# A change to a kernel

A Trainium2 kernel in raw Bass. Each change is traced through the code before it is run; then its result is given, and at the end why.

## The inputs

The reference program's inputs, by name, type and shape:

~~~text
x: float32 [64, 32, 512]
itok_B_0_7: int32 [64]
itok_B_2182_4065: int32 [64]
itok_Bx16_0_63: int32 [64, 16]
itok_B_207_1644: int32 [64]
_lenS: int32 [64]
L0_cond_W_sess: float32 [8, 32, 64]
L0_cond_b_sess: float32 [8, 64]
L0_cond_W2: float32 [64, 32]
L0_cond_b2: float32 [32]
L0_ffn_W: float32 [512, 512]
L0_ffn_b: float32 [512]
L0_ffn_Wq: float32 [256, 512]
L0_ffn_Wk: float32 [256, 512]
L0_ffn_A: float32 [8, 16, 512]
L0_ffn_Bm: float32 [8, 512, 16]
L1_cond_Wq: float32 [4096, 512]
L1_cond_Wk: float32 [1024, 512]
L1_cond_Wv: float32 [1024, 512]
L1_cond_Wo: float32 [512, 4096]
L1_cond_q_norm_w: float32 [128]
L1_cond_k_norm_w: float32 [128]
L1_cond_k_cache: float32 [64, 32, 8, 128]
L1_cond_v_cache: float32 [64, 32, 8, 128]
L1_ffn_weight: float32 [512, 512]
L1_ffn_bias: float32 [512]
L1_ffn_gate_w: float32 [8, 512]
L1_ffn_in_channel_scale: float32 [8, 512]
L1_ffn_out_channel_scale: float32 [8, 512]
~~~

## The kernel

This version passes the check below. Parts that the changes do not touch are left out, as marked.

~~~python
import math
from contextlib import ExitStack
import numpy as np
import concourse.bass as bass
from concourse import mybir
F32 = mybir.dt.float32
F32R = mybir.dt.float32r
I32 = mybir.dt.int32
ALU = mybir.AluOpType
ACT = mybir.ActivationFunctionType
AX = mybir.AxisListType
P = 128
B, S, D = 64, 32, 512
BT = P // S
NT = B // BT
# ... lines 16 to 18 left out
HQ, HK, HD = 32, 8, 128
REP = HQ // HK
# ... lines 21 to 26 left out
WO_PIECE = 4
# ... lines 28 to 32 left out
def started(turn):
    return not (isinstance(turn, int) and turn == 0)
def split3(pe, out, lhs, rhs, start, stop):
    pe.matmul(out, lhs[0], rhs[0], start=start, stop=False)
    pe.matmul(out, lhs[0], rhs[1], start=False, stop=False)
    return pe.matmul(out, lhs[1], rhs[0], start=False, stop=stop)
def tables(nc, t, d):
    with ExitStack() as ctx:
        def sb(name, shape, dt=F32):
            return ctx.enter_context(nc.sbuf_tensor(name, shape, dt))
        def sem(name):
            return ctx.enter_context(nc.semaphore(name))
        ids_i = sb("ids_i", [P, B], I32)
        counts_i = sb("counts_i", [P, B], I32)
        table_i = sb("table_i", [P, B * NPP], I32)
        frames_i = sb("frames_i", [P, B], I32)
        cached_i = sb("cached_i", [P, B], I32)
        chan_i = sb("chan_i", [P, 1], I32)
        time_i = sb("time_i", [P, DC], I32)
        key_i = sb("key_i", [P, L], I32)
        slots = sb("slots", [P, BT])
        chan_f = sb("chan_f", [P, 1])
        ids_f = sb("ids_f", [P, B])
        id_f = sb("id_f", [P, NT])
        count_f = sb("count_f", [P, NT])
        seen = sb("seen", [P, NT])
        frames_f = sb("frames_f", [P, B])
        time_f = sb("time_f", [P, DC])
        start_f = sb("start_f", [P, NT])
        pages_f = sb("pages_f", [P, B, G4])
        ids_in = sem("c_ids_in")
        loaded = sem("c_loaded")
# ... lines 65 to 71 stand in the diff
        @block.sync
        def _(sp):
            def everywhere(dst, src):
                return sp.dma_start(dst[:], src.rearrange("(o n) -> o n", o=1).to_broadcast([dst.shape[0], src.shape[0]]))
            everywhere(ids_i, d["ids"]).then_inc(ids_in, 16)
            for dst, src in ((counts_i, d["counts"]), (table_i, d["table"]), (frames_i, d["frames"]),
                             (cached_i, d["cached"])):
                n_loads[0] += 1
                everywhere(dst, src).then_inc(loaded, 16)
            sp.wait_ge(zeroed, 1)
            for i in range(2):
                sp.dma_start(t["bs"][:, i, :], d["b_sess"]).then_inc(t["small_in"], 16)
                sp.dma_start(t["w2"][i * HID:(i + 1) * HID, i * S:(i + 1) * S], d["w2"]).then_inc(t["small_in"], 16)
            for dst, src in ((t["b2"], d["b2"]), (t["freq"], d["freq"]), (t["qw"], d["qw"]), (t["kw"], d["kw"]),
                             (t["bias0"], d["b0"])):
                everywhere(dst, src).then_inc(t["small_in"], 16)
        @block.vector
        def _(dve):
            done = [0]
            def then(ins):
                done[0] += 1
                ins.then_inc(step, 1)
                dve.wait_ge(step, done[0])
            def of_tile(dst, src):
                for j in range(BT):
                    rows = slice(j * S, (j + 1) * S)
                    ins = nc.vector.tensor_copy(dst[rows, :], src[rows, :].rearrange("p (t j) -> p t j", j=BT)[:, :, j])
                return ins
            dve.wait_ge(made, 5)
            dve.wait_ge(ids_in, 16)
            then(nc.vector.tensor_copy(ids_f[:], ids_i[:]))
            then(nc.vector.tensor_copy(chan_f[:], chan_i[:]))
            then(nc.vector.tensor_scalar(t["onehot"][:], ids_f[0:8, :], chan_f[0:8, 0:1], None, ALU.is_equal))
            then(nc.vector.tensor_scalar(chan_i[:], chan_i[:], S - 1, None, ALU.bitwise_and))
            then(nc.vector.tensor_copy(chan_f[:], chan_i[:]))
# ... lines 107 to 113 stand in the diff
            dve.wait_ge(slots_made, BT)
            then(nc.vector.tensor_tensor(t["seen4"][:], slots[:].unsqueeze(1).to_broadcast([P, NT, BT]),
                                         seen[:].unsqueeze(2).to_broadcast([P, NT, BT]), ALU.mult))
            then(nc.vector.tensor_copy(time_f[:], time_i[:]))
            then(nc.vector.tensor_copy(frames_f[:], frames_i[:]))
            for c in range(DC):
                then(nc.vector.tensor_scalar(t["tmask"][:, c, :], frames_f[:], time_f[:, c:c + 1], None, ALU.is_gt))
            then(of_tile(start_f, cached_i))
            then(nc.vector.tensor_scalar(t["pos"][:], start_f[:], chan_f[:, 0:1], None, ALU.add))
            then(nc.vector.tensor_copy(t["cached"][:], cached_i[:]))
            then(nc.vector.tensor_copy(t["key_no"][:], key_i[:]))
            for j in range(G4):
                rows = slice(j * S, (j + 1) * S)
                then(nc.vector.tensor_copy(pages_f[rows, :, :],
                                           table_i[rows, :].rearrange("p (b c j) -> p b c j", j=G4, b=B)[:, :, :, j]))
            then(nc.vector.tensor_scalar(pages_f[:], pages_f[:], float(PSIZE), chan_f[:, 0:1], ALU.mult, ALU.add))
            then(nc.vector.tensor_copy(t["vrows"][:], pages_f[:]))
        @block.gpsimd
        def _(pool):
            nc.gpsimd.memset(t["w2"][:], 0.0).then_inc(zeroed, 1)
            nc.gpsimd.iota(chan_i[:], pattern=[[0, 1]], base=0, channel_multiplier=1).then_inc(made, 1)
            nc.gpsimd.iota(time_i[:], pattern=[[P, DC]], base=0, channel_multiplier=1).then_inc(made, 1)
            nc.gpsimd.iota(key_i[:], pattern=[[1, L]], base=0, channel_multiplier=0).then_inc(made, 1)
            nc.gpsimd.memset(t["ident"][:], 0.0).then_inc(made, 1)
            nc.gpsimd.memset(slots[:], 0.0).then_inc(made, 1)
            pool.wait_ge(made, 5)
            for j in range(BT):
                nc.gpsimd.memset(slots[j * S:(j + 1) * S, j:j + 1], 1.0).then_inc(slots_made, 1)
# ... lines 142 to 152 stand in the diff
    with eng.Fori(1, NT // 2 - 1) as pair:
        for u in range(2):
            body(pair * 2 + u, u, pair)
    for u in range(2):
        body(NT - 2 + u, u, NT // 2 - 1)
def below(tile, n):
    return isinstance(tile, int) and tile < n
def among_last(tile, n):
    return isinstance(tile, int) and tile >= NT - n
def sessions(nc, t, d):
    with ExitStack() as ctx:
        def sb(name, shape, dt=F32):
            return ctx.enter_context(nc.sbuf_tensor(name, shape, dt))
        def ps(name, shape):
            return ctx.enter_context(nc.psum_tensor(name, shape, F32))
        def sem(name):
            return ctx.enter_context(nc.semaphore(name))
        xt = [sb(f"s_xt{i}", [P, D]) for i in range(2)]
        wcur = [sb(f"wcur{i}", [P, BT, HID]) for i in range(2)]
        hid = [[sb(f"hid{i}_{k}", [P, D]) for k in range(2)] for i in range(2)]
        bsel = sb("bsel", [P, NT * 2])
        angle, turn = t["cosq"][:, :, 0:HD // 2], t["cosq"][:, :, HD // 2:HD]
        ypre = sb("ypre", [P, DC, BT, S])
        psH = [[ps(f"psH{i}_{k}", [P, D]) for k in range(2)] for i in range(2)]
# ... lines 177 to 182 stand in the diff
        hid_mm = sem("s_hid_mm")
        hid_ready = sem("s_hid_ready")
        y_mm = sem("s_y_mm")
        ypre_ready = sem("s_ypre_ready")
        yT_ready = sem("s_yT_ready")
        angle_step = sem("s_angle_step")
        block = ctx.enter_context(nc.Block())
        @block.sync
        def _(sp):
            def load(tile, u):
                if not below(tile, 2):
                    sp.wait_ge(hid_mm, tile - 1)
                sp.dma_start(xt[u][:], d["x"][bass.ds(tile * P, P), :]).then_inc(x_in[u], 16)
            for u in range(2):
                load(u, u)
            sp.dma_start(t["w0"][:], d["w0"]).then_inc(t["weights_in"], 16)
            sp.dma_start(t["wqk"][:, :, 0, :], d["wq0"]).then_inc(t["weights_in"], 16)
            sp.dma_start(t["wqk"][:, :, 1, :], d["wk0"]).then_inc(t["weights_in"], 16)
            sp.dma_start(t["wa"][:], d["wa"]).then_inc(t["weights_in"], 16)
            sp.dma_start(t["bm"][:], d["bm"]).then_inc(t["weights_in"], 16)
            with sp.Fori(1, NT // 2) as pair:
                for u in range(2):
# ... lines 205 to 210 stand in the diff
                ins.then_inc(angle_step, 1)
                pool.wait_ge(angle_step, done[0])
            part = t["part"]
            pool.wait_ge(t["small_in"], 16 * t["smalls"])
            then(nc.gpsimd.tensor_tensor(angle, t["pos"][:].unsqueeze(2).to_broadcast([P, NT, HD // 2]),
                                         t["freq"][:].unsqueeze(1).to_broadcast([P, NT, HD // 2]), ALU.mult))
            for quarter, out in ((0.0, t["sin"]), (0.25, t["cos"])):
                then(nc.gpsimd.tensor_scalar(turn, angle, 1 / (2 * math.pi), quarter, ALU.mult, ALU.add))
                then(nc.gpsimd.tensor_scalar(turn, turn, ROUND, -ROUND, ALU.add, ALU.add))
                for n, pi2 in enumerate((PI2_A, PI2_B, PI2_C)):
                    then(nc.gpsimd.tensor_scalar(part[:], turn, -pi2, None, ALU.mult))
                    then(nc.gpsimd.tensor_tensor(out[:], part[:], angle if n == 0 else out[:], ALU.add))
                then(nc.gpsimd.tensor_scalar(out[:], out[:], quarter * 2 * math.pi, 3.1415925, ALU.add, ALU.min))
                then(nc.gpsimd.tensor_scalar(out[:], out[:], -3.1415925, None, ALU.max))
        @block.tensor
        def _(pe):
            def hidden(tile, u, turn):
                pe.wait_ge(x_in[u], 16 * (turn + 1))
                pe.wait_ge(wcur_ready, tile + 1)
                if not below(tile, 2):
                    pe.wait_ge(hid_ready, tile - 1)
                for k in range(2):
                    mm = pe.matmul(psH[u][k][:], wcur[u][:, 2 * k:2 * k + 2, :].rearrange("p j h -> p (j h)"), xt[u][:],
                                   start=True, stop=True)
                mm.then_inc(hid_mm, 1)
            def body(tile, u, turn):
                if not among_last(tile, 1):
                    hidden(tile + 1, 1 - u, turn + u)
                pe.wait_ge(hid_ready, tile + 1)
                if not below(tile, 2):
                    pe.wait_ge(ypre_ready, tile - 1)
                for c in range(DC):
                    for k in range(2):
                        mm = pe.matmul(psY[u][:, c, 2 * k:2 * k + 2, :], hid[u][k][:, c * P:(c + 1) * P], t["w2"][:],
                                       start=True, stop=True)
                mm.then_inc(y_mm, 1)
            pe.wait_ge(t["small_in"], 16 * t["smalls"])
            pe.matmul(psB[:], t["bs"][:].rearrange("s i h -> s (i h)"), t["onehot"][:], start=True, stop=True)\
                .then_inc(bias_mm, 1)
            hidden(0, 0, 0)
            pairs(pe, body)
        @block.scalar
        def _(act):
            def body(tile, u, turn):
                act.wait_ge(hid_mm, tile + 1)
                if not below(tile, 2):
                    act.wait_ge(y_mm, tile - 1)
                for k in range(2):
                    ins = nc.scalar.activation(hid[u][k][:], psH[u][k][:], ACT.Gelu,
                                               bias=bsel[:, bass.ds(tile * 2 + k, 1)])
                ins.then_inc(hid_ready, 1)
            act.wait_ge(bias_ready, 2)
            pairs(act, body)
        @block.vector
        def _(dve):
# ... lines 266 to 272 stand in the diff
                                        .to_broadcast([P, BT, HID]), ALU.mult).then_inc(wcur_ready, 1)
            def body(tile, u, turn):
                if not among_last(tile, 2):
                    weights(tile + 2, u)
                dve.wait_ge(y_mm, tile + 1)
                nc.vector.tensor_tensor(ypre[:], psY[u][:],
                                        t["b2"][:].unsqueeze(1).unsqueeze(1).to_broadcast([P, DC, BT, S]),
                                        ALU.add).then_inc(ypre_ready, 1)
                dve.wait_ge(ypre_ready, tile + 1)
                nc.vector.tensor_tensor(t["yT"][:, :, bass.ds(tile * P, P)].rearrange("p c (b s) -> p c b s", s=S), ypre[:],
                                        t["tmask"][:, :, bass.ds(tile * BT, BT)].unsqueeze(3)
                                        .to_broadcast([P, DC, BT, S]), ALU.mult).then_inc(yT_ready, 1)
                dve.wait_ge(yT_ready, tile + 1)
            dve.wait_ge(bias_mm, 1)
            for i in range(2):
                half = slice(i * HID, (i + 1) * HID)
                nc.vector.tensor_copy(bsel[half, :], psB[half, :].rearrange("p (n i) -> p n i", i=2)[:, :, i])\
                    .then_inc(bias_ready, 1)
            for u in range(2):
                weights(u, u)
            pairs(dve, body)
def layer0(nc, t, d):
    with ExitStack() as ctx:
        def sb(name, shape, dt=F32):
            return ctx.enter_context(nc.sbuf_tensor(name, shape, dt))
        def ps(name, shape):
            return ctx.enter_context(nc.psum_tensor(name, shape, F32))
        def sem(name):
            return ctx.enter_context(nc.semaphore(name))
        xt = [sb(f"xt{i}", [P, D]) for i in range(2)]
        x1 = [sb(f"x1_{i}", [P, D]) for i in range(2)]
        yt = [sb(f"yt{i}", [P, DC, P]) for i in range(2)]
        kk = sb("kk", [P, NE * DK])
        prod = sb("prod", [P, NE * DK])
        sc = sb("sc", [P, NE])
        negm = sb("negm", [P, 1])
        ex = sb("ex", [P, NE])
        tot = sb("tot", [P, 1])
        rtot = sb("rtot", [P, 1])
        wn = sb("wn", [P, NE])
        wh = sb("wh", [P, NE, RANK])
        whT = sb("whT", [P, P])
        psR = [ps(f"psR{i}", [P, D]) for i in range(2)]
        psQK = ps("psQK", [P, 2, NE * DK])
        psA = ps("psA", [P, NE, RANK])
        psT = ps("psT", [P, P])
        psX = ps("psX", [P, DC, P])
        x_in = [sem(f"l0_x_in{i}") for i in range(2)]
        x1_out = [sem(f"l0_x1_out{i}") for i in range(2)]
        yt_ready = sem("l0_yt_ready")
        qk_mm = sem("l0_qk_mm")
# ... lines 324 to 341 left out
        block = ctx.enter_context(nc.Block())
        @block.sync
        def _(sp):
            def load(tile, u):
                if not below(tile, 2):
                    sp.wait_ge(xb_ready, tile - 1)
                sp.dma_start(xt[u][:], d["x"][bass.ds(tile * P, P), :]).then_inc(x_in[u], 16)
            def body(tile, u, turn):
# ... lines 350 to 352 left out
                sp.dma_start(d["x1"][bass.ds(tile * P, P), :], x1[u][:]).then_inc(x1_out[u], 16)
# ... lines 354 to 361 left out
        def _(pool):
            done = [0]
            def then(ins):
                done[0] += 1
                ins.then_inc(table_step, 1)
                pool.wait_ge(table_step, done[0])
# ... lines 368 to 378 left out
        def _(pe):
# ... lines 380 to 386 left out
            def body(tile, u, turn):
# ... lines 388 to 409 left out
        def _(act):
            def tile_sources(tile, u):
                if not below(tile, 2):
                    act.wait_ge(sum_mm, tile - 1)
                nc.scalar.activation(yt[u][:], t["yT"][:, :, bass.ds(tile * P, P)], ACT.Copy).then_inc(yt_ready, 1)
            def high(tile):
                act.wait_ge(xT_mm, tile + 1)
                nc.scalar.activation(t["xThi"][:, :, bass.ds(tile * P, P)], psX[:], ACT.Copy).then_inc(hi_ready, 1)
            def body(tile, u, turn):
# ... lines 419 to 434 left out
        def _(dve):
            def low(tile):
                dve.wait_ge(hi_ready, tile + 1)
                nc.vector.tensor_tensor(t["xTlo"][:, :, bass.ds(tile * P, P)], psX[:],
                                        t["xThi"][:, :, bass.ds(tile * P, P)].bitcast(F32),
                                        ALU.subtract).then_inc(lo_ready, 1)
            def residual(tile, u, turn):
                dve.wait_ge(x_in[u], 16 * (turn + 1))
                if not below(tile, 2):
                    dve.wait_ge(x1_out[u], 16 * turn)
                    dve.wait_ge(xT_mm, tile - 1)
                nc.vector.tensor_tensor(x1[u][:], xt[u][:], t["bias0"][:], ALU.add).then_inc(xb_ready, 1)
            def body(tile, u, turn):
# ... lines 448 to 460 left out
                residual(tile, u, turn)
# ... lines 462 to 468 left out
def projections(nc, t, d):
    NQ, NKC = HQ * HD // D, HK * HD // D
    NG = NQ + 2 * NKC
    U = 4
    with ExitStack() as ctx:
        def sb(name, shape, dt=F32):
            return ctx.enter_context(nc.sbuf_tensor(name, shape, dt))
        def ps(name, shape):
            return ctx.enter_context(nc.psum_tensor(name, shape, F32))
        def sem(name):
            return ctx.enter_context(nc.semaphore(name))
# ... lines 480 to 507 left out
        block = ctx.enter_context(nc.Block())
        NN = (NQ + NKC) * NT
        def is_first(n, count):
            return isinstance(n, int) and n < count
        @block.sync
        def _(sp):
            def load(g, w):
                sp.dma_start(wraw[w][:], d["wqkv"][bass.ds(g, 1), :, :, :].rearrange("a p c n -> (a p) c n"))\
                    .then_inc(w_in[w], 16)
            def chunk(g, w, store):
                if not (isinstance(g, int) and g >= NG - 2):
                    sp.wait_ge(wlo_ready, g * DC + DC)
                    load(g + 2, w)
                with sp.Fori(0, NT // 2) as pair:
                    for u in range(2):
                        sp.wait_ge(stage_ready, g * NT + pair * 2 + u + 1)
                        store(g, pair * 2 + u, u)
            def queries(g, tile, u):
                dst = d["qT"].rearrange("(t j) p (g n) -> t g p j n", j=BT, g=NQ)
                sp.dma_start(dst[bass.ds(tile, 1), bass.ds(g, 1), :, :, :].rearrange("a b p j n -> (a b p) j n"),
                             stage[u][:].rearrange("p j h s -> p j (h s)")).then_inc(stored[u], 16)
            def keys(g, tile, u):
                dst = d["kTn"].rearrange("(t j) p (g n) -> t g p j n", j=BT, g=NKC)
                sp.dma_start(dst[bass.ds(tile, 1), bass.ds(g - NQ, 1), :, :, :].rearrange("a b p j n -> (a b p) j n"),
                             stage[u][:].rearrange("p j h s -> p j (h s)")).then_inc(stored[u], 16)
            def values(g, tile, u):
                sp.dma_start(d["vn"][bass.ds(tile * P, P), (g - NQ - NKC) * D:(g - NQ - NKC + 1) * D],
                             stage[u][:].rearrange("p j h s -> p (j h s)")).then_inc(stored[u], 16)
            with sp.Fori(0, NQ // 2) as pair:
                for w in range(2):
# ... lines 538 to 551 stand in the diff
        def _(pool):
            nc.gpsimd.memset(eps[:], EPS).then_inc(eps_ready, 1)
            def body(turn, u):
                n = turn * U + u
                pool.wait_ge(parts_ready, n + 1)
                nc.gpsimd.tensor_tensor(straight[u % 2][:], straight[u % 2][:], crossed[u % 2][:], ALU.add)\
                    .then_inc(sum_ready, 1)
                if started(turn):
                    pool.wait_ge(heads_mm, n - 3)
                pool.wait_ge(sum_ready, n + 1)
                nc.gpsimd.tensor_tensor(turned[u][:], straight[u % 2][:],
                                        rstd[:, u, :].unsqueeze(2).to_broadcast([P, G4, HD]), ALU.mult)\
                    .then_inc(turned_ready, 1)
            for u in range(U):
                body(0, u)
            with pool.Fori(1, NN // U) as turn:
                for u in range(U):
                    body(turn, u)
            for c in range(L // P):
                nc.gpsimd.indirect_dma_start(t["vst0"][:, c, :], None, d["v"],
                                             bass.IndirectOffsetOnAxis(t["vrows"][:, 0, c:c + 1], 0))\
                    .then_inc(t["v_in0"], 16)
        @block.tensor
        def _(pe):
            def transposes(m, i):
                pe.wait_ge(turned_ready, m + 1)
                if not is_first(m, 2):
                    pe.wait_ge(stage_ready, m - 1)
                for h in range(G4):
# ... lines 581 to 583 left out
            def chunk(g, w, heads):
                if not is_first(g, 1):
                    pe.wait_ge(wlo_ready, g * DC + DC)
                for tile in range(NT):
                    n = g * NT + tile
                    if heads and not is_first(n, U):
                        pe.wait_ge(parts_ready, n - 3)
                    if not heads:
                        pe.wait_ge(stage_ready, n - 3)
                    cols = slice(tile * P, (tile + 1) * P)
                    for c in range(DC):
                        if is_first(n, 1):
                            pe.wait_ge(wlo_ready, c + 1)
                        mm = split3(pe, psP[tile % U][:].rearrange("p h n -> p (h n)"),
                                    (t["xThi"][:, c, cols], t["xTlo"][:, c, cols]),
                                    (whi[w][:, c, :], wlo[w][:, c, :]), c == 0, c == DC - 1)
                    mm.then_inc(proj_mm, 1)
                    if heads and not is_first(n, 2):
                        transposes(n - 2, tile + 2)
            for w in range(2):
                chunk(w, w, True)
            with pe.Fori(1, (NQ + NKC) // 2) as pair:
                for w in range(2):
                    chunk(pair * 2 + w, w, True)
            for i in range(2):
                transposes(NN - 2 + i, U - 2 + i)
            for w in range(2):
                chunk(NQ + NKC + w, w, False)
        @block.scalar
        def _(act):
            def weights(g, w, turn):
                act.wait_ge(w_in[w], 16 * (turn + 1))
                if started(turn):
                    act.wait_ge(proj_mm, (g - 1) * NT)
                for c in range(DC):
                    nc.scalar.activation(whi[w][:, c, :], wraw[w][:, c, :], ACT.Copy).then_inc(whi_ready, 1)
            def norms(turn, u):
                n = turn * U + u
# ... lines 622 to 629 left out
            def copy_out(turn, u):
                m = turn * U + u - 2
                act.wait_ge(heads_mm, m + 1)
                if not is_first(m, 2):
                    act.wait_ge(stored[u % 2], 16 * (2 * turn + (u - 2) // 2))
                nc.scalar.activation(stage[u % 2][:].rearrange("p j h s -> p h j s"), psTr[u % 2][:], ACT.Copy)\
                    .then_inc(stage_ready, 1)
            def chunk(g, w, turn0, peel):
                weights(g + 1, 1 - w, turn0 + w)
                if peel:
                    for u in range(U):
                        norms(0, u)
                        if u >= 2:
                            copy_out(0, u)
                with act.Fori(1 if peel else 0, NT // U) as k:
                    for u in range(U):
                        norms(g * (NT // U) + k, u)
                        copy_out(g * (NT // U) + k, u)
            act.wait_ge(eps_ready, 1)
            weights(0, 0, 0)
            chunk(0, 0, 0, True)
            chunk(1, 1, 0, False)
            with act.Fori(1, (NQ + NKC) // 2) as pair:
                for w in range(2):
                    chunk(pair * 2 + w, w, pair, False)
            for u in range(2):
                copy_out(NN // U, u)
            weights(NG - 1, 1, NG // 2 - 1)
            with act.Fori(NN // U, NG * NT // U) as turn:
                for u in range(U):
                    n = turn * U + u
                    act.wait_ge(proj_mm, n + 1)
                    act.wait_ge(stored[u % 2], 16 * (2 * turn + u // 2))
# ... lines 663 to 666 left out
        def _(dve):
            def weights(g, w):
                for c in range(DC):
                    dve.wait_ge(whi_ready, g * DC + c + 1)
                    nc.vector.tensor_tensor(wlo[w][:, c, :], wraw[w][:, c, :], whi[w][:, c, :].bitcast(F32),
                                            ALU.subtract).then_inc(wlo_ready, 1)
            def norms(turn, u, tile, cos, sin):
                n = turn * U + u
# ... lines 675 to 679 left out
                c = cos[:, bass.ds(tile, 1), :].to_broadcast([P, G4, HD])
                s = sin[:, bass.ds(tile, 1), :].to_broadcast([P, G4, HD])
# ... lines 682 to 685 left out
            def chunk(g, w, cos, sin, peel=False):
                weights(g + 1, 1 - w)
                if peel:
                    for u in range(U):
                        norms(0, u, u, cos, sin)
                with dve.Fori(1 if peel else 0, NT // U) as k:
                    for u in range(U):
                        norms(g * (NT // U) + k, u, k * U + u, cos, sin)
            weights(0, 0)
            chunk(0, 0, t["cosq"], t["sinq"], True)
            chunk(1, 1, t["cosq"], t["sinq"])
            with dve.Fori(1, NQ // 2) as pair:
                for w in range(2):
                    chunk(pair * 2 + w, w, t["cosq"], t["sinq"])
            for w in range(2):
                chunk(NQ + w, w, t["cosk"], t["sink"])
            weights(NG - 1, 1)
def attention(nc, t, d):
    ROWS = REP * S
    NH = HK
# ... lines 706 to 715 left out
    with ExitStack() as ctx:
        def sb(name, shape, dt=F32):
            return ctx.enter_context(nc.sbuf_tensor(name, shape, dt))
        def ps(name, shape):
            return ctx.enter_context(nc.psum_tensor(name, shape, F32))
        def sem(name):
            return ctx.enter_context(nc.semaphore(name))
# ... lines 723 to 767 left out
        block = ctx.enter_context(nc.Block())
# ... lines 769 to 776 left out
        def _(sp):
# ... lines 778 to 780 left out
            def batch(g, j, early=False):
                b, i = g * BT + j, j % 2
                if not early:
                    sp.reg_add(used, used, NH)
                    sp.wait_ge(zeroed, 1)
                    sp.wait_ge(klo_ready, used)
                if not zero(b):
                    sp.load(pages, d["table"].rearrange("(o n) -> o n", o=1)[:, bass.ds(b * NPP, NPP)])
                    for k in range(NPP):
                        page = sp.snap(pages[k], min_val=0, max_val=PAGES - 1)
                        sp.dma_start(kst[i][:, k, :, :].rearrange("p h n -> p (h n)"),
                                     d["kT"][bass.ds(page, 1), :, :].rearrange("a p n -> (a p) n")).then_inc(k_in[i], 16)
                sp.dma_start(kst[i][:, NPP, :, :].rearrange("p h n -> p (h n)"),
                             d["kTn"][bass.ds(b, 1), :, :].rearrange("a p n -> (a p) n")).then_inc(k_in[i], 16)
                if not early:
                    sp.wait_ge(qlo_ready, b - 1)
                sp.dma_start(qst[i][:], d["qT"][bass.ds(b, 1), :, :].rearrange("a p n -> (a p) n")).then_inc(q_in[i], 16)
            def new_values(g, j):
                b = g * BT + j
                if not zero(b):
                    sp.wait_ge(pv_mm, b * NH)
                src = d["vn"].rearrange("(b s) (q h n) -> h b s q n", s=S, q=HK // G4, h=G4)
                for h in range(G4):
                    sp.dma_start(vnew[h * S:(h + 1) * S, :, h, :],
                                 src[h, bass.ds(b, 1), :, :, :].rearrange("a s q n -> (a s) q n")).then_inc(vnew_in, 16)
            batch(0, 0, True)
            batch(0, 1, True)
            sp.wait_ge(zeroed, 1)
            new_values(0, 0)
            batch(0, 2)
# ... lines 811 to 825 stand in the diff
            copied = pool.alloc_register("copied")
            pool.reg_mov(copied, 0)
            def values(g, j, early=False):
                b, i = g * BT + j, j % 2
                if not early:
                    pool.wait_ge(pv_mm, b * NH - NH)
                nc.gpsimd.tensor_copy(rows[i][:], t["vrows"][:, bass.ds(b, 1), :].rearrange("p a c -> p (a c)"))\
                    .then_inc(rows_ready, 1)
                pool.reg_add(copied, copied, 1)
                pool.wait_ge(zeroed, 1)
                pool.wait_ge(rows_ready, copied)
                gather(i, 0)
            def gather(i, c):
                nc.gpsimd.indirect_dma_start(vst[i][:, c, :], None, d["v"],
                                             bass.IndirectOffsetOnAxis(rows[i][:, c:c + 1], 0)).then_inc(v_in[i], 16)
            def low(g, l):
                m, i, h = g * STEPS + l, l // NH % 2, l % NH
                pool.wait_ge(khi_ready, m + 1)
                nc.gpsimd.tensor_tensor(klo[:, h, :].rearrange("p (k n) -> p k n", n=PSIZE), kst[i][:, :, h, :],
                                        khi[:, h, :].rearrange("p (k n) -> p k n", n=PSIZE).bitcast(F32), ALU.subtract)\
                    .then_inc(klo_ready, 1)
            for l in range(SPLIT):
                low(0, l)
            values(0, 1, True)
            for c in range(1, CH):
                gather(1, c)
            def group(g, last):
                for l in range(STEPS):
                    if l + SPLIT < STEPS or not last:
                        low(g, l + SPLIT)
                    if (l // NH + 1 < BT or not last) and not zero(g * STEPS + l, NH):
                        if l % NH == 0:
                            values(g, l // NH + 1)
# ... lines 859 to 862 left out
        def _(pe):
            def scores(g, l):
# ... lines 865 to 872 left out
                qs = slice(h * ROWS, (h + 1) * ROWS)
                for k in range(2):
                    ks = slice(k * HW, (k + 1) * HW)
# ... lines 876 to 878 left out
            def transposes(g, l, last=False):
# ... lines 880 to 886 left out
                if l % G4 == G4 - 1:
                    pe.wait_ge(s_ready, m + 1 if last and l == STEPS - 1 else m + 3)
                    first = l % NH - G4 + 1
                    pe.transpose(psN, pn_sb[:, first:first + G4, :].rearrange("p h s -> p (h s)"),
                                 t["ident"][:]).then_inc(pTn_mm, 1)
            def products(g, l):
                m, i, h = g * STEPS + l, l // NH % 2, l % NH
                quad = g * QUADS + l // G4
                turn = g * (BT // 2) + l // NH // 2 + 1
                out = psO[l // G4 % 2]
                if h == 0:
                    pe.wait_ge(v_in[i], 16 * CH * turn)
# ... lines 899 to 925 left out
        def _(act):
# ... lines 927 to 978 left out
            def send(g, q):
# ... lines 980 to 984 left out
                act.dma_start(dst[bass.ds(tile, 1), :, q // 2 % BT, i, :].rearrange("a p n -> (a p) n"), oT[i][:])\
# ... lines 986 to 991 left out
        def _(dve):
            def queries(g, j):
# ... lines 994 to 998 left out
                nc.vector.tensor_scalar(mask[i][:, 0:L], t["key_no"][:],
                                        t["cached"][:, bass.ds(b, 1)], MASKED, ALU.is_ge, ALU.mult).then_inc(mask_ready, 1)
# ... lines 1001 to 1055 left out
def output_ffn(nc, t, d):
    PARTS = 4
    HP = HQ // PARTS
    HR = HQ // 2
    WR = WO_PIECE
    with ExitStack() as ctx:
        def sb(name, shape, dt=F32):
            return ctx.enter_context(nc.sbuf_tensor(name, shape, dt))
        def ps(name, shape):
            return ctx.enter_context(nc.psum_tensor(name, shape, F32))
        def sem(name):
            return ctx.enter_context(nc.semaphore(name))
        wohi = sb("wohi", [P, HQ, D], F32R)
        place = [t["wo_first_at"], nc.sbuf_base]
        wo = [t["wo_first"], sb("wo_second", [P, HQ // 2, D])]
        wolo = [nc.alloc_sbuf_tensor_at(f"wolo{i}", [P, HQ // 2, D], F32R, offset=place[i]) for i in range(2)]
        raw = [sb(f"raw{i}", [P, HR * P]) for i in range(2)]
        oThi = sb("oThi", [P, HQ, P], F32R)
        oTlo = sb("oTlo", [P, HQ, P], F32R)
# ... lines 1075 to 1125 left out
        block = ctx.enter_context(nc.Block())
        NW = HQ // WR
        NH2 = NW // 2
        def piece(k):
            i, at = k // NH2, slice(k % NH2 * WR, (k % NH2 + 1) * WR)
            return [w[:, part, :].rearrange("p h n -> p (h n)")
                    for w, part in ((wo[i], at), (wohi, slice(k * WR, (k + 1) * WR)), (wolo[i], at))]
# ... lines 1133 to 1141 left out
        def _(sp):
            def raw_heads(tile, i):
                src = d["oT"].rearrange("(t j) p (q n) -> t q p j n", j=BT, q=2)
                sp.dma_start(raw[i][:].rearrange("p (j n) -> p j n", j=BT),
                             src[bass.ds(tile, 1), i, :, :, :].rearrange("a p j n -> (a p) j n")).then_inc(raw_in[i], 16)
            for i in range(2):
                raw_heads(0, i)
            for k in range(NH2, NW):
                sp.dma_start(piece(k)[0], d["wo"][:, k * WR:(k + 1) * WR, :].rearrange("p h n -> p (h n)"))\
# ... lines 1151 to 1162 left out
            def body(tile, u):
# ... lines 1164 to 1170 left out
                else:
                    sp.wait_ge(fin_ready, tile)
                    sp.dma_start(d["out"][bass.ds((tile - 1) * P, P), :], att[:]).then_inc(fin_out, 16)
                sp.dma_start(x1b[:], d["x1"][bass.ds(tile * P, P), :]).then_inc(x1_in, 16)
# ... lines 1175 to 1196 left out
        def _(pe):
            def product(tile, u, k):
# ... lines 1199 to 1204 left out
                for h in (2 * k, 2 * k + 1):
                    mm = split3(pe, psW[u][:], (oThi[:, h, :], oTlo[:, h, :]),
                                (wohi[:, h, :], wolo[h // HR][:, h % HR, :]), h == 0, h == HQ - 1)
# ... lines 1208 to 1257 left out
        def _(act):
            def weights(k):
                if k < NH2:
                    act.wait_ge(t["wo_first_in"], 16 * NH2)
                else:
                    act.wait_ge(wo_in[k - NH2], 16)
                src, high_part, _ = piece(k)
                nc.scalar.activation(high_part, src, ACT.Copy).then_inc(wo_high, 1)
# ... lines 1266 to 1304 left out
            for q in range(PARTS):
                high(0, 0, q)
                for k in range(q * NW // PARTS, (q + 1) * NW // PARTS):
                    weights(k)
# ... lines 1309 to 1324 left out
        def _(dve):
            def weights(k):
                dve.wait_ge(wo_high, k + 1)
                src, high_part, low_part = piece(k)
                nc.vector.tensor_tensor(low_part, src, high_part.bitcast(F32), ALU.subtract).then_inc(wo_low, 1)
            def low(tile, q):
# ... lines 1331 to 1333 left out
                for j in range(BT):
                    at = (slice(None), slice(q * HP, (q + 1) * HP), slice(j * S, (j + 1) * S))
                    ins = nc.vector.tensor_tensor(oTlo[at], src[:, j, :, :], oThi[at].bitcast(F32), ALU.subtract)
                ins.then_inc(oT_low, 1)
            for q in range(PARTS):
                low(0, q)
                for k in range(q * NW // PARTS, (q + 1) * NW // PARTS):
                    weights(k)
# ... lines 1342 to 1383 left out
def adaln_ffn_program(nc, d):
    with ExitStack() as ctx:
        def sb(name, shape, dt=F32):
            return ctx.enter_context(nc.sbuf_tensor(name, shape, dt))
# ... lines 1388 to 1393 left out
        far = ctx.enter_context(ExitStack())
        with ExitStack() as early:
            def sbe(name, shape, dt=F32):
                return early.enter_context(nc.sbuf_tensor(name, shape, dt))
            t["xThi"] = sbe("xThi", [P, DC, B * S], F32R)
            t["xTlo"] = sbe("xTlo", [P, DC, B * S], F32R)
            for name in ("cosq", "sinq", "cosk", "sink"):
                t[name] = sbe(name, [P, NT, HD])
            t["wraw"] = [sbe(f"wraw{i}", [P, DC, D]) for i in range(2)]
            t["wraw_in"] = [early.enter_context(nc.semaphore(f"wraw_in{i}")) for i in range(2)]
            with ExitStack() as first:
                def sbf(name, shape, dt=F32):
                    return first.enter_context(nc.sbuf_tensor(name, shape, dt))
                t["w2"] = sbf("w2", [P, 2 * S])
                t["b2"] = sbf("b2", [P, S])
                t["bs"] = sbf("bs", [8, 2, HID])
                t["bias0"] = sbf("bias0", [P, D])
                t["freq"] = sbf("freq", [P, HD // 2])
                t["qw"] = sbf("qw", [P, HD])
                t["kw"] = sbf("kw", [P, HD])
                t["onehot"] = sbf("onehot", [8, B])
                t["wrows"] = sbf("wrows", [P, NT], I32)
                t["wsel"] = sbf("wsel", [P, NT, HID])
                t["seen4"] = sbf("seen4", [P, NT, BT])
                t["tmask"] = sbf("tmask", [P, DC, B])
                t["pos"] = sbf("pos", [P, NT])
                for name in ("part", "sin", "cos"):
                    t[name] = sbf(name, [P, NT, HD // 2])
                t["yT"] = sbf("yT", [P, DC, B * S])
                t["w0"] = sbf("w0", [P, DC, D])
                t["wqk"] = sbf("wqk", [P, DC, 2, NE * DK])
                t["wa"] = sbf("wa", [P, DC, NE * RANK])
# ... lines 1426 to 1432 stand in the diff
                layer0(nc, t, d)
            t["kst0"] = far.enter_context(nc.sbuf_tensor("kst0", [P, NPP + 1, HK, PSIZE], F32, side="right"))
            t["vst0"] = far.enter_context(nc.sbuf_tensor("vst0", [P, L // P, HK * HD], F32, side="right"))
            t["k_in0"] = far.enter_context(nc.semaphore("k_in0"))
            t["v_in0"] = far.enter_context(nc.semaphore("v_in0"))
            projections(nc, t, d)
        t["wo_first_at"] = nc.sbuf_base
        t["wo_first"] = sb("wo_first", [P, HQ // 2, D])
        t["wo_first_in"] = ctx.enter_context(nc.semaphore("wo_first_in"))
        attention(nc, t, d)
        far.close()
        output_ffn(nc, t, d)
def kernel(**inputs):
    import concourse.bacc as bacc
    from concourse.bass_utils import run_bass_kernel_spmd
    def flat(name, shape):
        return np.asarray(inputs[name]).reshape(shape)
    def by_chunk(w):
        w = np.asarray(w)
        return w.T.reshape(-1, P, w.shape[0]).transpose(1, 0, 2)
    wqkv = np.concatenate([np.asarray(inputs[f"L1_cond_{n}"]) for n in ("Wq", "Wk", "Wv")])
    freq = (1.0 / np.float32(THETA) ** (np.arange(0, HD, 2, dtype=np.float32) / np.float32(HD))).astype(np.float32)
    arrays = {
        "x": flat("x", (B * S, D)),
        "ids": flat("itok_B_0_7", (B,)),
        "frames": flat("itok_B_2182_4065", (B,)),
        "table": flat("itok_Bx16_0_63", (B * NPP,)),
        "cached": flat("itok_B_207_1644", (B,)),
        "counts": flat("_lenS", (B,)),
        "freq": freq,
        "w_sess": flat("L0_cond_W_sess", (8 * S, HID)),
# ... lines 1464 to 1477 left out
        "wo": flat("L1_cond_Wo", (D, HQ, HD)).transpose(2, 1, 0),
# ... lines 1479 to 1488 left out
    for name, shape in (("x1", (B * S, D)), ("qT", (B, HD, HQ * S)), ("kTn", (B, HD, HK * S)),
                        ("vn", (B * S, HK * HD)), ("oT", (B, HD, HQ * S))):
# ... lines 1491 to 1495 left out
~~~

## The check

Each version is built for the chip and then run in the instruction-level simulator with its race detector on. The run must end, and the outputs must be finite and agree with the reference within bounds. A version can fail by a data race, a semaphore race, a deadlock, NaN or inf, wrong values, a read of memory that it has not written, or a refusal by the build. The simulator fills memory that was never written with NaN and refuses most reads of bytes that still belong to an earlier tile.

## Change 1, to the kernel above

~~~diff
--- before.py
+++ after.py
@@ -65,7 +65,6 @@
         made = sem("c_made")
         zeroed = sem("c_zeroed")
         slots_made = sem("c_slots_made")
-        rows_at = []
         step = sem("c_step")
         block = ctx.enter_context(nc.Block())
         n_loads = [0]
@@ -107,7 +106,6 @@
             then(of_tile(id_f, ids_f))
             then(nc.vector.tensor_scalar(id_f[:], id_f[:], float(S), chan_f[:, 0:1], ALU.mult, ALU.add))
             then(nc.vector.tensor_copy(t["wrows"][:], id_f[:]))
-            rows_at.append(done[0])
             dve.wait_ge(loaded, 16 * n_loads[0])
             then(of_tile(count_f, counts_i))
             then(nc.vector.tensor_scalar(seen[:], count_f[:], chan_f[:, 0:1], None, ALU.is_gt))
@@ -142,11 +140,6 @@
             pool.wait_ge(slots_made, BT)
             nc.gpsimd.affine_select(out=t["ident"][:], in_=t["ident"][:], compare_op=ALU.not_equal, fill=1.0,
                                     base=0, pattern=[[-1, P]], channel_multiplier=1).then_inc(made, 1)
-            pool.wait_ge(step, rows_at[0])
-            for tile in range(NT):
-                nc.gpsimd.indirect_dma_start(t["wsel"][:, tile, :], None, d["w_sess"],
-                                             bass.IndirectOffsetOnAxis(t["wrows"][:, tile:tile + 1], 0))\
-                    .then_inc(t["session_in"], 16)
 def pairs(eng, body):
     for u in range(2):
         body(u, u, 0)
@@ -177,6 +170,7 @@
         psY = [ps(f"psY{i}", [P, DC, BT, S]) for i in range(2)]
         psB = ps("psB", [P, B])
         x_in = [sem(f"s_x_in{i}") for i in range(2)]
+        session_in = sem("s_session_in")
         bias_mm = sem("s_bias_mm")
         bias_ready = sem("s_bias_ready")
         wcur_ready = sem("s_wcur_ready")
@@ -205,6 +199,10 @@
                     load(pair * 2 + u, u)
         @block.gpsimd
         def _(pool):
+            for tile in range(NT):
+                nc.gpsimd.indirect_dma_start(t["wsel"][:, tile, :], None, d["w_sess"],
+                                             bass.IndirectOffsetOnAxis(t["wrows"][:, tile:tile + 1], 0))\
+                    .then_inc(session_in, 16)
             done = [0]
             def then(ins):
                 done[0] += 1
@@ -266,7 +264,7 @@
             def weights(tile, u):
                 if not below(tile, 2):
                     dve.wait_ge(hid_mm, tile - 1)
-                dve.wait_ge(t["session_in"], 16 * (tile + 1))
+                dve.wait_ge(session_in, 16 * (tile + 1))
                 nc.vector.tensor_tensor(wcur[u][:],
                                         t["wsel"][:, bass.ds(tile, 1), :].to_broadcast([P, BT, HID]),
                                         t["seen4"][:, bass.ds(tile, 1), :].rearrange("p a j -> p (a j)").unsqueeze(2)
@@ -538,14 +536,14 @@
                     chunk(pair * 2 + w, w, queries)
             for w in range(2):
                 chunk(NQ + w, w, keys)
-            for w in range(2):
-                chunk(NQ + NKC + w, w, values)
             pages = [sp.alloc_register(f"page0_{k}") for k in range(NPP)]
             sp.load(pages, d["table"].rearrange("(o n) -> o n", o=1)[:, 0:NPP])
             for k in range(NPP):
                 page = sp.snap(pages[k], min_val=0, max_val=PAGES - 1)
                 sp.dma_start(t["kst0"][:, k, :, :].rearrange("p h n -> p (h n)"),
                              d["kT"][bass.ds(page, 1), :, :].rearrange("a p n -> (a p) n")).then_inc(t["k_in0"], 16)
+            for w in range(2):
+                chunk(NQ + NKC + w, w, values)
             for u in range(2):
                 sp.wait_ge(stored[u], 16 * NG * NT // 2)
         @block.gpsimd
@@ -811,15 +809,15 @@
             new_values(0, 1)
             batch(0, 3)
             new_values(0, 2)
+            for k in range(HQ // 2 // WO_PIECE):
+                heads = slice(k * WO_PIECE, (k + 1) * WO_PIECE)
+                sp.dma_start(t["wo_first"][:, heads, :].rearrange("p h n -> p (h n)"),
+                             d["wo"][:, heads, :].rearrange("p h n -> p (h n)")).then_inc(t["wo_first_in"], 16)
             with sp.Fori(1, NG) as g:
                 for j in range(BT):
                     batch(g, j)
                     new_values(g, j - 1)
             new_values(NG, -1)
-            for k in range(HQ // 2 // WO_PIECE):
-                heads = slice(k * WO_PIECE, (k + 1) * WO_PIECE)
-                sp.dma_start(t["wo_first"][:, heads, :].rearrange("p h n -> p (h n)"),
-                             d["wo"][:, heads, :].rearrange("p h n -> p (h n)")).then_inc(t["wo_first_in"], 16)
         @block.gpsimd
         def _(pool):
             nc.gpsimd.memset(vnew[:], 0.0).then_inc(zeroed, 1)
@@ -1426,7 +1424,6 @@
                 t["bm"] = sbf("bm", [NE * RANK, D])
                 t["small_in"] = first.enter_context(nc.semaphore("small_in"))
                 t["smalls"] = 9
-                t["session_in"] = first.enter_context(nc.semaphore("session_in"))
                 t["weights_in"] = first.enter_context(nc.semaphore("weights_in"))
                 tables(nc, t, d)
                 sessions(nc, t, d)
~~~

### Trace

1. Hunks in order.
   - `tables`, three hunks: drops `rows_at`, its append on the vector engine, and pool's `wait_ge(step, rows_at[0])` with the 16 gathers into `t["wsel"]`.
   - `sessions`: adds semaphore `session_in`, puts the 16 gathers first on pool, and changes the wait in `weights` to the new name.
   - `projections`, sync queue: the page loads into `t["kst0"]` (`k_in0`) now precede the two `values` chunks.
   - `attention`, sync queue: the `wo_first` loads (`wo_first_in`) move ahead of the `Fori(1, NG)` loop.
   - Program: drops `t["session_in"]`.

2. Who writes `wrows` before the moved gathers read it? `then(nc.vector.tensor_copy(t["wrows"][:], id_f[:]))` in `tables` writes it, and `then` makes the vector engine wait for that instruction's own increment. The gathers now sit in the next `nc.Block()` with no semaphore of their own. Whether a block's end orders engines shows in unchanged accesses. Pool reads `t["pos"]` in `sessions` after waiting only for `small_in`, which sync's DMAs raise. The tensor engine reads `t["onehot"]` behind the same wait. Vector writes both in `tables`. These cross-engine reads have no other order, so the block boundary must supply it, and `wrows` is covered by the same boundary. No printed line writes `wrows` later.

3. Names and counts. `rows_at` had one definition, one append and one use, all removed. `step` keeps its increments and vector waits. NT = 64/4 = 16, so pool raises `session_in` by 16 × 16 = 256. Vector's `weights(0,0)` waits for 16, `weights(1,1)` for 32, `weights(9,1)` for 160, and `weights(15,1)`, called from body 13, for 256. The last wait needs the full sum, so no increment is outstanding when the semaphore is released with the `sessions` stack. `smalls` stays 9, because the gathers never counted there.

4. Can a partial wait on `session_in` be met by the wrong gathers? The Trainium skill's DMA page warns that DMAs in flight on one semaphore can fill each other's counts, and that descriptors of one engine start in order. Here up to 16 gathers share it, and `16 * (tile + 1)` is a partial count for tiles 0 to 14. For a single queue, each of the 16 engines posts its +1 by a strongly ordered write, yet a fast engine could post for gather 1 before a slow one posts for gather 0. On silicon that is a real suspicion. The earlier form had the same 16 gathers, queue and partial waits, only issued one block earlier. Nothing printed awaits their completion at the end of `tables`. The block ends elsewhere also leave DMAs open: `wo_first_in` and `v_in0` are carried across for later waits. The exposure is thus the same kind, but gathers starting later make overlap with the waits likelier. This stays open as a residual risk: it would become new only if a block's end drained pool's gathers.

5. Deadlock around the gathers? They are first on pool and wait for nothing in `sessions`. The angle work follows with its own `angle_step`. Vector `weights(0)` needs gather 0 and raises `wcur_ready`; the tensor engine's `hidden(0)` needs that. No wait returns to pool, so the chain closes.

6. `kst0` loads moved up. NQ = 8, NKC = 2, NG = 12. The values chunks are g = 10 and 11, where `g >= NG - 2` skips `load`, so the moved lines do not pass any weight load. `kst0` is allocated on the right before `projections` runs and stays live until `far.close()`, after `layer0` ended. The source is the input `d["kT"]`, and no printed line here writes `kst0` otherwise. `k_in0` gets the same number of increments. The page registers are not read after the `kst0` loads, so they do not stay live over the two values loops, and pressure is no worse. The final `stored` waits are unchanged.

7. `wo_first` loads moved up. HQ // 2 // WO_PIECE = 4 DMAs, total 64, against the consumer's `16 * NH2` with NH2 = 8 // 2 = 4. The buffer is allocated by `sb("wo_first", …)` before `attention` and held to the end. The old tenant of those bytes is `xThi`, last read in `projections` and closed by its block. The overlay `wolo0` at `wo_first_at` is created only in `output_ffn`. The attention allocations left out cannot be checked, but a live tensor keeps its bytes. The four DMAs wait for nothing, so the `Fori` behind them is only delayed.

8. Weighing. No certain fault was found. The riskiest new access is the gather's read of `wrows`, closed by the block boundary after `then(... t["wrows"] ...)`. The residual is a semaphore race on the partial `session_in` waits, only if the boundary formerly hid it. Forecast: the version passes.

Verdict before the run: it passes the check (chance of passing: 80 in 100).

### Result

The version failed with a semaphore race.

~~~text
SemaphoreRace: DVE (I-484) waits for semaphore $112 s_session_in >= 16, which can be met by Pool (I-210) (incremented it to 16) and also by Pool (I-255) (incremented it to 256): on hardware the wait may pass after either.
~~~

## Trying a fix

Step 4 found this. The message's DVE wait, `>= 16`, is `weights(0, 0)`; Pool's I-210 and I-255 are the first and sixteenth gathers, the latter reaching 256. Nothing orders later gathers after the first or that wait. The wait must count all sixteen; the other partial `session_in` waits share the slip.

~~~diff
--- before.py
+++ after.py
@@ -265,5 +265,5 @@
                 if not below(tile, 2):
                     dve.wait_ge(hid_mm, tile - 1)
-                dve.wait_ge(session_in, 16 * (tile + 1))
+                dve.wait_ge(session_in, 16 * NT)
                 nc.vector.tensor_tensor(wcur[u][:],
                                         t["wsel"][:, bass.ds(tile, 1), :].to_broadcast([P, BT, HID]),
~~~

Sixteen gathers add 16 each, so `16 * NT` is 256, the whole sum. No increment is left outside the count, and every call of `weights` uses this wait, the looped ones included. Pool issues the gathers without waiting for vector, so no cycle arises. `wo_first_in` is already awaited at its full 64. The remaining risk is a second fault behind the first, in the moved `kst0` or `wo_first` loads, whose consumers are partly left out. Chance of passing: 88 in 100.

The patched version passed the check.

The run confirms that one full-count wait closes the race and that no second fault stood behind it; the patched version was not run on a chip. It orders more than the data needs: `weights(0, 0)` reads only gather 0's rows, yet now waits for all sixteen. The gathers stay in `sessions`, as the change intended.

## Why change 1 failed

The Trainium skill's DMA page gives the rule: a DMA's engines post their +1s separately, so DMAs in flight on one semaphore can fill each other's counts. On a chip `weights(0, 0)` could read `wsel` before its rows land; the page reports stale reads from this pattern on trn2. Before the change, likely the end of the `tables` block ordered the gathers before the waits; no printed line shows it.

The trace in hindsight. Step 4 raised the right question and left it unresolved: "The exposure is thus the same kind, but gathers starting later make overlap with the waits likelier." It assumed that the earlier form was as exposed, although step 2 had just relied on the block boundary for order. Later waits on `wo_first_in` and `v_in0` do not show that a block's end leaves DMAs open, and the earlier form had passed this same check.

Producer and partial waits now share one block. The later gathers are ordered neither after those waits nor after the gathers that the waits count, which condemns the waits for tiles 0 to 14.

Step 8 then ranked the `wrows` read above this and called the fault conditional on what the boundary did before. Whether the old form was safe did not bear on the new form's fault. The counts in steps 3, 6 and 7 stand. The `wo_first_in` loads also share a semaphore, but the printed wait takes all 64, which avoids this ambiguity.

To carry over. When DMAs are moved relative to their waits, into the same block or otherwise, check whether several in flight share a semaphore that is awaited at a partial count. If so, any of them can help to meet the wait, unless each increment that the wait does not count is ordered after the wait or after the increments that it counts.
